# A change to a kernel

A Trainium2 kernel in Tile for eight cores. Each change is traced through the code before it is run; then its result is given, and at the end why.

## The reference

~~~python
import numpy as np
import jax
import jax.numpy as jnp
def _softmax(x, axis=-1):
    return jax.nn.softmax(x, axis=axis)
def _gelu(x):
    return jax.nn.gelu(x, approximate=True)
def _silu(x):
    return jax.nn.silu(x)
def _sigmoid(x):
    return jax.nn.sigmoid(x)
def _layernorm(x, axis=-1, eps=1e-05):
    m = jnp.mean(x, axis=axis, keepdims=True)
    v = jnp.var(x, axis=axis, keepdims=True)
    return (x - m) / jnp.sqrt(v + eps)
def _scatter_add(tgt, idx, src, axis=0):
    return tgt.at[idx].add(src)
def _segment_sum(src, seg, n):
    return jax.ops.segment_sum(src, seg, n)
kernel_name = 'mk_macaron_d1_jaxref_r4_429858'
def setup_float32(seed: int=0):
    np.random.seed(seed)
    _w = jnp.asarray
    def _L0_attn_setup():
        import jax, jax.numpy as jnp
        import numpy as np
        def _sin_rpe(Lq, d_model, dtype):
            inv_freq = 1.0 / 10000.0 ** (jnp.arange(0, d_model, 2, dtype=jnp.float32) / d_model)
            pos = jnp.arange(-(Lq - 1), Lq, dtype=jnp.float32)
            ang = pos[:, None] * inv_freq[None, :]
            emb = jnp.zeros((2 * Lq - 1, d_model), dtype=jnp.float32)
            emb = emb.at[:, 0::2].set(jnp.sin(ang)).at[:, 1::2].set(jnp.cos(ang))
            return emb.astype(dtype)
        def _rel_shift(x):
            B, H, Lq, Lr = x.shape
            xp = jnp.concatenate([jnp.zeros((B, H, Lq, 1), x.dtype), x], axis=-1)
            xp = xp.reshape(B, H, Lr + 1, Lq)
            return xp[:, :, 1:].reshape(B, H, Lq, Lr)[..., Lr - Lq:]
        key = jax.random.key(0)
        ks = jax.random.split(key, 7)
        B, Lq, D, H = (1, 512, 256, 16)
        d_head = D // H
        s = 0.02
        return {'w': jax.random.normal(ks[0], (B, Lq, D), jnp.float32), 'Wq': jax.random.normal(ks[1], (D, D), jnp.float32) * s, 'Wk': jax.random.normal(ks[2], (D, D), jnp.float32) * s, 'Wv': jax.random.normal(ks[3], (D, D), jnp.float32) * s, 'Wr': jax.random.normal(ks[4], (D, D), jnp.float32) * s, 'u_bias': jax.random.normal(ks[5], (H, d_head), jnp.float32) * 0.02, 'v_bias': jax.random.normal(ks[6], (H, d_head), jnp.float32) * 0.02}
    _L0_attn_in = _L0_attn_setup()
    def _L0_ffn_setup():
        import jax, jax.numpy as jnp
        import numpy as np
        TOP_K = 2
        key = jax.random.key(0)
        k1, k2, k3, k4 = jax.random.split(key, 4)
        B_, S, D = (4, 2048, 256)
        E, R = (8, 16)
        x = jax.random.normal(k1, (B_, S, D), dtype=jnp.float32)
        Wg = jax.random.normal(k2, (D, E), dtype=jnp.float32) * 0.02
        A = jax.random.normal(k3, (E, D, R), dtype=jnp.float32) * 0.02
        Bm = jax.random.normal(k4, (E, R, D), dtype=jnp.float32) * 0.02
        return {'x': x, 'Wg': Wg, 'A': A, 'B': Bm}
    _L0_ffn_in = _L0_ffn_setup()
    _d = {'L0_attn_w': _L0_attn_in['w'], 'L0_attn_Wq': _L0_attn_in['Wq'], 'L0_attn_Wk': _L0_attn_in['Wk'], 'L0_attn_Wv': _L0_attn_in['Wv'], 'L0_attn_Wr': _L0_attn_in['Wr'], 'L0_attn_u_bias': _L0_attn_in['u_bias'], 'L0_attn_v_bias': _L0_attn_in['v_bias'], 'L0_ffn_Wg': _L0_ffn_in['Wg'], 'L0_ffn_A': _L0_ffn_in['A'], 'L0_ffn_B': _L0_ffn_in['B']}
    _x0 = _d['L0_attn_w']
    _d['L0_attn_w'] = jax.random.normal(jax.random.fold_in(jax.random.key(0), 1), (2, 2048, 256), dtype=_x0.dtype)
    del _x0
    return _d
def reference_float32(L0_attn_w, L0_attn_Wq, L0_attn_Wk, L0_attn_Wv, L0_attn_Wr, L0_attn_u_bias, L0_attn_v_bias, L0_ffn_Wg, L0_ffn_A, L0_ffn_B):
    def _L0_attn_ref(w, Wq, Wk, Wv, Wr, u_bias, v_bias):
        import jax, jax.numpy as jnp
        import numpy as np
        def _sin_rpe(Lq, d_model, dtype):
            inv_freq = 1.0 / 10000.0 ** (jnp.arange(0, d_model, 2, dtype=jnp.float32) / d_model)
            pos = jnp.arange(-(Lq - 1), Lq, dtype=jnp.float32)
            ang = pos[:, None] * inv_freq[None, :]
            emb = jnp.zeros((2 * Lq - 1, d_model), dtype=jnp.float32)
            emb = emb.at[:, 0::2].set(jnp.sin(ang)).at[:, 1::2].set(jnp.cos(ang))
            return emb.astype(dtype)
        def _rel_shift(x):
            B, H, Lq, Lr = x.shape
            xp = jnp.concatenate([jnp.zeros((B, H, Lq, 1), x.dtype), x], axis=-1)
            xp = xp.reshape(B, H, Lr + 1, Lq)
            return xp[:, :, 1:].reshape(B, H, Lq, Lr)[..., Lr - Lq:]
        B, Lq, D = w.shape
        H, d_head = u_bias.shape
        scale = 1.0 / np.sqrt(d_head).astype(np.float32)
        r = _sin_rpe(Lq, D, w.dtype)
        q = (w @ Wq.T).reshape(B, Lq, H, d_head).transpose(0, 2, 1, 3)
        k = (w @ Wk.T).reshape(B, Lq, H, d_head).transpose(0, 2, 1, 3)
        v = (w @ Wv.T).reshape(B, Lq, H, d_head).transpose(0, 2, 1, 3)
        rp = (r @ Wr.T).reshape(2 * Lq - 1, H, d_head).transpose(1, 0, 2)
        AC = jnp.einsum('bhid,bhjd->bhij', q + u_bias[None, :, None, :], k)
        BD = jnp.einsum('bhid,hjd->bhij', q + v_bias[None, :, None, :], rp)
        BD = _rel_shift(BD)
        attn = jax.nn.softmax((AC + BD) * scale, axis=-1)
        out = jnp.einsum('bhij,bhjd->bhid', attn, v)
        return out.transpose(0, 2, 1, 3).reshape(B, Lq, D)
    def _L0_ffn_ref(x, Wg, A, B):
        import jax, jax.numpy as jnp
        import numpy as np
        TOP_K = 2
        D = x.shape[-1]
        E = Wg.shape[-1]
        xs = x.reshape(-1, D)
        gate_logits = xs @ Wg
        topw, sel = jax.lax.top_k(gate_logits, TOP_K)
        topw = jax.nn.softmax(topw.astype(jnp.float32), axis=-1).astype(x.dtype)
        cw = jnp.sum(jax.nn.one_hot(sel, E, dtype=x.dtype) * topw[..., None], axis=1)
        h = jnp.einsum('td,edr->ter', xs, A)
        hw = h * cw[..., None]
        out = jnp.einsum('ter,erd->td', hw, B)
        return out.reshape(x.shape)
    x = L0_attn_w
    x = x + 0.5 * _L0_ffn_ref(_layernorm(x, axis=-1), L0_ffn_Wg, L0_ffn_A, L0_ffn_B)
    x = x + _L0_attn_ref(_layernorm(x, axis=-1), L0_attn_Wq, L0_attn_Wk, L0_attn_Wv, L0_attn_Wr, L0_attn_u_bias, L0_attn_v_bias)
    x = x + 0.5 * _L0_ffn_ref(_layernorm(x, axis=-1), L0_ffn_Wg, L0_ffn_A, L0_ffn_B)
    return x
_drawn_inputs = setup_float32
def setup_float32(seed=0):
    import zlib
    import numpy as np
    out = dict(_drawn_inputs(seed))
    spreads = {}
    factors = {'L0_attn_Wq': 8.0,
     'L0_attn_Wk': 8.0,
     'L0_attn_Wv': 7.583,
     'L0_attn_Wr': 8.0,
     'L0_attn_u_bias': 8.0,
     'L0_attn_v_bias': 8.0,
     'L0_ffn_Wg': 3.617,
     'L0_ffn_A': 3.114,
     'L0_ffn_B': 3.123}
    for name, (base, spread) in spreads.items():
        noise = np.random.default_rng([zlib.crc32(name.encode()), seed]).standard_normal(out[name].shape)
        drawn = base * np.exp(spread * noise) if base else spread * noise
        out[name] = jnp.asarray(drawn.astype(out[name].dtype))
    for name, factor in factors.items():
        out[name] = (out[name] * factor).astype(out[name].dtype)
    return out
def setup_inputs():
    return {k: jnp.asarray(v).astype(jnp.bfloat16) for k, v in setup_float32(0).items()}
def reference(**inputs):
    out = reference_float32(**{k: v.astype(jnp.float32) for k, v in inputs.items()})
    return jax.tree.map(lambda v: v.astype(jnp.bfloat16), out)
~~~

## The kernel

This version passes the check below.

~~~python
import numpy as np
import ml_dtypes
import concourse.bass as bass
from concourse import mybir
from concourse.kernels.custom_comms.mesh import tile_mesh_allgather_device, tile_mesh_alltoall_device
F32 = mybir.dt.float32
BF16 = mybir.dt.bfloat16
F16 = mybir.dt.float16
U8 = mybir.dt.uint8
AF = mybir.ActivationFunctionType
ALU = mybir.AluOpType
AX = mybir.AxisListType
PSUM = bass.MemoryType.PSUM
GROUPS = [list(range(8))]
L = 2048
D = 256
NF = 64
CH = 512
WIN = 1024
RANK = 111
SHIFT = 2.76
def input_shard_spec():
    eight = ("core_a", "core_b", "hbm")
    return {
        "L0_attn_Wq": (eight, None),
        "L0_attn_Wk": (eight, None),
        "L0_attn_Wv": (eight, None),
        "L0_attn_Wr": (eight, None),
        "L0_attn_u_bias": (eight, None),
        "L0_attn_v_bias": (eight, None),
    }
def _bf(a):
    return np.ascontiguousarray(a, dtype=np.float64).astype(np.float32).astype(ml_dtypes.bfloat16)
def _hf(a):
    return np.ascontiguousarray(a, dtype=np.float64).astype(np.float16)
def _tables():
    om = 1.0 / 10000.0 ** (np.arange(0, D, 2) / D)
    nh, ng, ext = 52, 12, 1.2
    step = 2 * np.pi / ((L + CH) * ext)
    nu = np.concatenate([om[:nh], (np.arange(ng) + 0.5) * step])
    def phi(y):
        return np.concatenate([np.sin(np.outer(y, nu)), np.cos(np.outer(y, nu))], 1)
    def emb(p):
        e = np.zeros((len(p), D))
        a = np.outer(p, om)
        e[:, 0::2] = np.sin(a)
        e[:, 1::2] = np.cos(a)
        return e
    dm = np.zeros((D, 8, 2 * NF))
    for ic in range(4):
        i0 = ic * CH
        for v in range(2):
            y = np.arange(-CH, i0 + CH + 1) if v == 0 else np.arange(i0 - CH, L)
            off = (L - 1 - i0) if v == 0 else (-i0 - 1 - L)
            p = phi(y)
            e = emb(y + off)
            lam = 1e-10 * len(y)
            dm[:, ic * 2 + v, :] = np.linalg.solve(p.T @ p + lam * np.eye(2 * NF), p.T @ e).T
    dm = dm.reshape(2, 128, 8, 128).transpose(1, 0, 2, 3)
    m = np.arange(WIN)
    ph = [phi(w * WIN + m) for w in range(2)]
    u, s, _ = np.linalg.svd(np.concatenate(ph, 1), full_matrices=False)
    u = u[:, :RANK] * np.sqrt(WIN)
    kb = np.zeros((128, 4, WIN))
    vt = np.zeros((128, 4, 2, 128))
    for g in range(4):
        rows = np.array([r for r in range(128) if not 32 * g <= r < 32 * g + 17])
        kb[rows, g, :] = u.T
        kb[32 * g + 16, g, :] = 1.0
        for w in range(2):
            vt[:, g, w, rows] = (u.T @ ph[w] / WIN).T
    l = np.arange(CH)
    tab = np.zeros((128, 2, CH))
    tab[:, 0] = np.concatenate([np.cos(np.outer(nu, l))] * 2, 0)
    tab[:, 1] = np.concatenate([np.sin(np.outer(nu, l))] * 2, 0)
    jj = np.arange(128)
    ident = np.eye(128)
    masks = np.zeros((128, 4, 128), np.uint8)
    masks[:] = (jj[:, None] >= jj[None, :])[:, None, :]
    rl = emb(np.array([-float(L)])).reshape(2, 128).T
    return _hf(dm), _hf(kb), _hf(vt), _hf(tab), _bf(ident), masks, _hf(rl)
class _Kernel:
    def __init__(self, tc, ins, out):
        self.tc, self.nc, self.ins, self.out = tc, tc.nc, ins, out
    def run(self):
        tc, nc = self.tc, self.nc
        from contextlib import ExitStack
        with ExitStack() as st:
            self.cp = st.enter_context(tc.tile_pool(name="const", bufs=1))
            self.wp = st.enter_context(tc.tile_pool(name="work", bufs=2))
            self.load()
            self.sa = st.enter_context(tc.tile_pool(name="sa", bufs=2, space=PSUM))
            self.mp = st.enter_context(tc.tile_pool(name="misc", bufs=4, space=PSUM))
            self.qa, self.dg, self.have = {}, {}, set()
            E = mybir.EngineType
            self.loaded, self.queue = False, []
            self.queries, self.keys = set(), set()
            with tc.manual_schedule(engines={E.PE}):
                for _ in self.ffn1(0):
                    pass
                self.weights()
                self.second = self.ffn1(1)
                for _ in range(5):
                    next(self.second)
                self.rest = self.qkv(0)
                while next(self.rest) != "ready":
                    pass
                for _ in self.prep(0, (0,)):
                    if len(self.keys) < 4:
                        next(self.rest)
            self.loaded = True
            self.ptp = st.enter_context(tc.tile_pool(name="pt", bufs=18))
            with tc.manual_schedule(engines={E.PE, E.Activation, E.DVE}):
                self.attention()
            self.guard()
    def misc(self, shape, dt=F32, name="m"):
        return self.mp.tile(shape, dt, name=name, tag="m")
    def load(self):
        nc, cp, ins = self.nc, self.cp, self.ins
        dm, kb, vt, tab, ident, masks, rl = _tables()
        def const(name, arr, dt, eng):
            d = nc.inline_tensor(arr, name=name)
            t = cp.tile(list(arr.shape), dt, name="c_" + name)
            eng.dma_start(out=t[:], in_=d[:])
            return t
        pid = nc.sync.partition_id()
        self.xb = cp.tile([128, 4, 256], BF16, name="xb")
        xv = ins["L0_attn_w"].flatten_outer_dims().rearrange("(t c p) d -> c p t d", t=4, c=8)
        nc.sync.dma_start(out=self.xb[:], in_=xv[bass.ds(pid, 1)].rearrange("c p t d -> (c p) t d"))
        self.ident = const("ident", ident, BF16, nc.scalar)
        self.idh = cp.tile([128, 128], F16, name="idh")
        nc.vector.tensor_copy(self.idh[:], self.ident[:])
        self.ga = cp.tile([128, 2, 136], BF16, name="ga")
        self.gah = cp.tile([128, 2, 136], F16, name="gah")
        self.bmh = cp.tile([128, 256], F16, name="bmh")
        nc.scalar.dma_start(out=self.ga[:, :, 0:8], in_=ins["L0_ffn_Wg"].rearrange("(h p) e -> p h e", p=128))
        for h in range(2):
            nc.scalar.dma_start(
                out=self.ga[:, h, 8:136].rearrange("p (e r) -> p e r", e=8),
                in_=ins["L0_ffn_A"][:, h * 128 : (h + 1) * 128, :].rearrange("e p r -> p e r"),
            )
        self.bm = cp.tile([128, 256], BF16, name="bm")
        nc.scalar.dma_start(out=self.bm[:], in_=ins["L0_ffn_B"].rearrange("e r d -> (e r) d"))
        nc.scalar.copy(self.gah[:], self.ga[:])
        nc.scalar.copy(self.bmh[:], self.bm[:])
        self.wst = cp.tile([128, 256], BF16, name="wst")
        for k, n in enumerate(("L0_attn_Wq", "L0_attn_Wk", "L0_attn_Wv", "L0_attn_Wr")):
            nc.sync.dma_start(out=self.wst[32 * k : 32 * k + 32, :], in_=ins[n])
        self.ub = cp.tile([128, 1], BF16, name="ub")
        self.vb = cp.tile([128, 1], BF16, name="vb")
        nc.gpsimd.memset(self.ub[:], 0.0)
        nc.gpsimd.memset(self.vb[:], 0.0)
        for g in range(4):
            for t, n in ((self.ub, "L0_attn_u_bias"), (self.vb, "L0_attn_v_bias")):
                nc.sync.dma_start(out=t[32 * g : 32 * g + 16, :], in_=ins[n][g % 2].unsqueeze(1))
        self.dm = const("dm", dm, F16, nc.sync)
        self.vt = const("vt", vt, F16, nc.sync)
        self.tab = const("tab", tab, F16, nc.sync)
        self.masks = const("masks", masks, U8, nc.sync)
        self.rl = const("rl", rl, F16, nc.scalar)
        self.rlm = cp.tile([128, 2], F16, name="rlm")
        self.sd = cp.tile([128, 2, 16, 2], F16, name="sd")
        self.vb32 = cp.tile([128, 1], F32, name="vb32")
        self.ub32 = cp.tile([128, 1], F32, name="ub32")
        self.vu32 = cp.tile([128, 1], F32, name="vu32")
        self.kaug = cp.tile([128, 4, L], F16, name="kaug")
        kbd = nc.inline_tensor(kb, name="kb")
        for g in range(4):
            for w in range(2):
                nc.sync.dma_start(out=self.kaug[:, g, w * WIN : (w + 1) * WIN], in_=kbd[:, g, :])
        self.half = cp.tile([128, 4], F32, name="half")
        nc.gpsimd.memset(self.half[:], -0.5)
        self.hmask = cp.tile([128, 2], F16, name="hmask")
        nc.gpsimd.memset(self.hmask[:], 0.0)
        self.blk = cp.tile([128, 128], BF16, name="blk")
        nc.gpsimd.memset(self.blk[:], 0.0)
        self.pick = cp.tile([128, 64], F16, name="pick")
        nc.gpsimd.memset(self.pick[:], 0.0)
        for g in range(4):
            r = slice(32 * g, 32 * g + 32)
            nc.gpsimd.memset(self.hmask[r, g % 2 : g % 2 + 1], 1.0)
            nc.gpsimd.memset(self.blk[r, r], 1.0)
            nc.gpsimd.memset(self.pick[r, 32 * (g % 2) + 16 : 32 * (g % 2) + 17], -SHIFT / (16 * CH))
        self.sel = cp.tile([128, 64], F16, name="sel")
        self.wkq = cp.tile([128, 2, 2, 64], F16, name="wkq")
        self.wt = cp.tile([128, 2, 4, 2, 32], F16, name="wt")
        nc.gpsimd.memset(self.wt[:], 0.0)
        self.vw = cp.tile([128, 2, 32], F16, name="vw")
        self.wrp = cp.tile([128, 8, 2, 128], F16, name="wrp")
        self.qu = cp.tile([128, L], F16, name="qu")
        self.qv = cp.tile([128, L + 2], F16, name="qv")
        nc.gpsimd.memset(self.qv[:, L : L + 2], 0.0)
        self.v = cp.tile([128, 2, 16, 2, 32], BF16, name="v")
        nc.vector.memset(self.v[:], 0.0)
        nc.vector.memset(self.v[:, :, :, :, 16:17], 1.0)
        self.fold = cp.tile([128, 32], BF16, name="fold")
        for g in range(4):
            r = slice(32 * g, 32 * g + 32)
            nc.vector.tensor_copy(self.fold[r, :], self.ident[r, r])
        self.x1 = cp.tile([128, 4, 256], F32, name="x1")
        self.every = [cp.tile([128, 8, 2, 2, 128], F16, name=f"every{b}") for b in range(2)]
        self.sums = cp.tile([128, 16, 4], F32, name="sums")
        width = [32, 32, 32, 34]
        self.send = [cp.tile([128, 8, width[t]], BF16, name=f"send{t}") for t in range(4)]
        self.recv = [cp.tile([128, 8, width[t]], BF16, name=f"recv{t}") for t in range(4)]
        self.y = [cp.tile([128, 1, 256], BF16, name=f"y{t}") for t in range(4)]
        self.all = [cp.tile([128, 8, 256], BF16, name=f"all{t}") for t in range(4)]
    def weights(self):
        nc = self.nc
        for h in range(2):
            ps = self.misc([128, 128], BF16, name="wtp")
            nc.tensor.transpose(ps[:], self.wst[:, h * 128 : h * 128 + 128], self.ident[:])
            nc.scalar.copy(self.wt[:, h, :, :, 0:16], ps[:].rearrange("p (w a b) -> p w a b", w=4, a=2))
            nc.scalar.copy(self.vw[:, h, :], ps[:, 64:96])
        for k in range(2):
            nc.vector.tensor_copy(self.wkq[:, :, k, :], self.wt[:, :, 1 - k, :, :].rearrange("p h a b -> p h (a b)"))
        for k in range(2):
            ps = self.misc([128, 512], name="wrps")
            for b in range(2):
                for h in range(2):
                    nc.tensor.matmul(
                        ps[64 * b : 64 * b + 64, :],
                        self.wt[:, h, 3, :, :].rearrange("p a b -> p (a b)"),
                        self.dm[:, h, 4 * k : 4 * k + 4, :].rearrange("p a b -> p (a b)"),
                        start=(h == 0),
                        stop=(h == 1),
                    )
            pv = ps[:].rearrange("p (a b) -> p a b", a=4)
            ks = slice(4 * k, 4 * k + 4)
            nc.scalar.copy(self.wrp[:, ks, 0, :], pv)
            nc.scalar.copy(self.wrp[:, ks, 1, 0:NF], pv[:, :, NF:])
            nc.scalar.mul(self.wrp[:, ks, 1, NF:], pv[:, :, 0:NF], -1.0)
        ps = self.misc([128, 1], name="rlps")
        for b in range(2):
            for h in range(2):
                nc.tensor.matmul(
                    ps[64 * b : 64 * b + 64, :],
                    self.wt[:, h, 3, :, :].rearrange("p a b -> p (a b)"),
                    self.rl[:, h : h + 1],
                    start=(h == 0),
                    stop=(h == 1),
                )
        rls = self.wp.tile([128, 1], F32, name="rls")
        nc.vector.tensor_copy(rls[:], ps[:])
        nc.vector.tensor_scalar(self.rlm[:], self.hmask[:], rls[:], None, ALU.mult)
        nc.vector.tensor_copy(self.vb32[:], self.vb[:])
        nc.vector.tensor_copy(self.ub32[:], self.ub[:])
        nc.vector.tensor_tensor(self.vu32[:], self.vb32[:], self.ub32[:], ALU.subtract)
    def norm(self, x, T, put):
        nc, wp = self.nc, self.wp
        st = wp.tile([128, T, 6], F32, name="st", tag=f"st{T}")
        mv = wp.tile([128, T, 2], F32, name="mv", tag=f"mv{T}")
        for t in range(T):
            nc.vector.bn_stats(st[:, t, :], x[:, t, :])
        for t in range(T):
            nc.vector.bn_aggr(mv[:, t, :], st[:, t, :])
        ve = wp.tile([128, T], F32, name="ve", tag=f"ve{T}")
        rs = wp.tile([128, T], F32, name="rs", tag=f"rs{T}")
        nc.vector.tensor_scalar(ve[:], mv[:, :, 1], 1e-5, None, ALU.add)
        nc.gpsimd.tensor_tensor(rs[:], ve[:], self.half[:, 0:T], ALU.pow)
        yield
        if self.loaded:
            yield
        xs = wp.tile([128, T, 256], F16, name="xs", tag=f"xs{T}")
        for t in range(T):
            nc.vector.tensor_scalar(xs[:, t, :], x[:, t, :], mv[:, t, 0:1], rs[:, t : t + 1], ALU.subtract, ALU.mult)
        yield
        ps = self.misc([128, 2, T, 128], F16, name="nps")
        for h in range(2):
            for t in range(T):
                nc.tensor.transpose(ps[:, h, t, :], xs[:, t, h * 128 : h * 128 + 128], self.idh[:])
        put(ps)
        yield
    def ffn(self, x, T, xout):
        nc, wp = self.nc, self.wp
        xt = wp.tile([128, 2, T, 128], F16, name="xt", tag=f"xt{T}")
        yield from self.norm(x, T, lambda ps: nc.vector.tensor_copy(xt[:], ps[:]))
        hp = self.misc([128, T, 136], name="hp")
        for t in range(T):
            for h in range(2):
                nc.tensor.matmul(hp[:, t, :], xt[:, h, t, :], self.gah[:, h, :], start=(h == 0), stop=(h == 1))
        hs = wp.tile([128, T, 136], F32, name="hs", tag=f"hs{T}")
        nc.vector.tensor_copy(hs[:], hp[:])
        lg = hs[:, :, 0:8]
        tp = wp.tile([128, T, 8], F32, name="tp", tag=f"tp{T}")
        for t in range(T):
            nc.vector.max(tp[:, t, :], lg[:, t, :])
        sm = wp.tile([128, T, 1], F32, name="sm", tag=f"sm{T}")
        nc.vector.tensor_tensor(sm[:], tp[:, :, 0:1], tp[:, :, 1:2], ALU.add)
        z = wp.tile([128, T, 8], F32, name="z", tag=f"z{T}")
        nc.vector.scalar_tensor_tensor(z[:], lg, -2.0, sm[:].to_broadcast([128, T, 8]), ALU.mult, ALU.add)
        nc.vector.tensor_scalar(z[:], z[:], 80.0, None, ALU.min)
        yield
        e = wp.tile([128, T, 8], F32, name="e", tag=f"e{T}")
        nc.scalar.activation(e[:], z[:], AF.Exp)
        mk = wp.tile([128, T, 8], F32, name="mk", tag=f"mk{T}")
        nc.vector.tensor_tensor(mk[:], lg, tp[:, :, 1:2].to_broadcast([128, T, 8]), ALU.is_ge)
        yield
        nc.vector.tensor_scalar(e[:], e[:], 1.0, None, ALU.add)
        nc.vector.reciprocal(e[:], e[:])
        cw = wp.tile([128, T, 8, 1], F32, name="cw", tag=f"cw{T}")
        nc.vector.tensor_tensor(cw[:, :, :, 0], mk[:], e[:], ALU.mult)
        hw = wp.tile([128, T, 8, 16], F16, name="hw", tag=f"hw{T}")
        nc.vector.tensor_tensor(
            hw[:], hs[:, :, 8:136].rearrange("p t (e r) -> p t e r", e=8), cw[:].to_broadcast([128, T, 8, 16]), ALU.mult
        )
        yield
        tps = self.misc([128, T, 128], F16, name="tps")
        for t in range(T):
            nc.tensor.transpose(tps[:, t, :], hw[:, t].rearrange("p e r -> p (e r)"), self.idh[:])
        ht = wp.tile([128, T, 128], F16, name="ht", tag=f"ht{T}")
        nc.vector.tensor_copy(ht[:], tps[:])
        yield
        op = self.misc([128, T, 256], name="op")
        for t in range(T):
            nc.tensor.matmul(op[:, t, :], ht[:, t, :], self.bmh[:], start=True, stop=True)
        nc.vector.scalar_tensor_tensor(xout, op[:], 0.5, x, ALU.mult, ALU.add)
        yield
    def ffn1(self, b):
        nc = self.nc
        s = slice(2 * b, 2 * b + 2)
        yield from self.ffn(self.xb[:, s, :], 2, self.x1[:, s, :])
        snd = self.cp.tile([128, 2, 2, 128], F16, name=f"snd{b}")
        yield from self.norm(self.x1[:, s, :], 2, lambda ps: nc.vector.tensor_copy(snd[:], ps[:]))
        tile_mesh_allgather_device(
            self.tc,
            self.every[b][:].rearrange("p R h t k -> p R (h t k)"),
            snd[:].rearrange("p h t k -> p (h t k)"),
            "R p f -> S p R f",
            replica_groups=GROUPS,
        )
    def qkv(self, b):
        nc = self.nc
        ev = self.every[b]
        r = slice(64 * b, 64 * b + 64)
        early = b == 0
        def proj(k, ic, name):
            tt, cc = ic // 2, ic % 2
            ps = self.misc([128, 512], name=name)
            for h in range(2):
                nc.tensor.matmul(
                    ps[r, :],
                    self.wt[:, h, k, :, :].rearrange("p a b -> p (a b)"),
                    ev[:, 4 * cc : 4 * cc + 4, h, tt, :],
                    start=(h == 0),
                    stop=(h == 1),
                )
            return ps
        def query(ic):
            tok = slice(ic * CH, ic * CH + CH)
            ps = proj(0, ic, "qps")
            aq = self.wp.tile([128, 512], F16, name="aq")
            if self.loaded:
                nc.vector.tensor_scalar(self.qu[r, tok], ps[r, :], self.ub[r, :], None, ALU.add)
                nc.vector.tensor_scalar(self.qv[r, tok], self.qu[r, tok], self.vu32[r, :], None, ALU.add)
                yield
                U16 = mybir.dt.uint16
                nc.vector.tensor_scalar(
                    aq[r, :].bitcast(U16), self.qu[r, tok].bitcast(U16), 0x7FFF, None, ALU.bitwise_and
                )
                yield
                yield
            else:
                nc.scalar.activation(aq[r, :], ps[r, :], AF.Abs, bias=self.ub32[r, :])
                nc.scalar.activation(self.qv[r, tok], ps[r, :], AF.Identity, bias=self.vb32[r, :])
                nc.vector.tensor_scalar(self.qu[r, tok], ps[r, :], self.ub[r, :], None, ALU.add)
            sh = self.misc([128, 512], name="sh")
            nc.tensor.matmul(sh[r, :], self.sel[r, :], aq[r, :], start=True, stop=True)
            nc.vector.tensor_tensor(self.qu[r, tok], self.qu[r, tok], sh[r, :], ALU.add)
            self.queries.add((b, ic))
            yield
            ps = self.misc([128, 4, 2], name="sdps")
            for t in range(4):
                a = ic * CH + t * 128
                nc.tensor.matmul(ps[:, t, :], self.qv[r, a : a + 128], self.rlm[r, :], start=True, stop=True)
            nc.vector.tensor_scalar(self.sd[:, b, 4 * ic : 4 * ic + 4, :], ps[:], -1.0, None, ALU.mult)
            yield
        def key(ic):
            tok = slice(ic * CH, ic * CH + CH)
            ps = proj(1, ic, "kps")
            self.keys.add((b, ic))
            if ic == 0:
                ks = self.wp.tile([128, 1], F32, name="ks")
                kh = self.wp.tile([128, 1], BF16, name="kh")
                nc.vector.tensor_reduce(ks[r, :], ps[r, :], AX.X, ALU.add, apply_absolute_value=True)
                nc.vector.tensor_copy(kh[r, :], ks[r, :])
            if not early:
                kst = self.wp.tile([128, 512], F16, name="kst")
                nc.vector.tensor_copy(kst[r, :], ps[r, :])
            for hh in range(2):
                g = 2 * b + hh
                rows = slice(32 * g, 32 * g + 16)
                if early:
                    nc.scalar.copy(self.kaug[rows, g, tok], ps[rows, :])
                else:
                    nc.sync.dma_start(out=self.kaug[rows, g, tok], in_=kst[rows, :])
            if ic == 0:
                if not early:
                    yield
                pk = self.misc([128, 1], name="pk")
                nc.tensor.matmul(pk[r, :], self.blk[r, r], kh[r, :], start=True, stop=True)
                nc.vector.tensor_copy(ks[r, :], pk[r, :])
                nc.vector.tensor_scalar(self.sel[r, :], self.pick[r, :], ks[r, :], None, ALU.mult)
            yield
        def both(ic):
            tok = slice(ic * CH, ic * CH + CH)
            aq = self.wp.tile([128, 512], F16, name="aq")
            kst = self.wp.tile([128, 512], F16, name="kst")
            ks = self.wp.tile([128, 1], F32, name="ks")
            kh = self.wp.tile([128, 1], BF16, name="kh")
            ps = self.misc([128, 512], name="kq")
            for h in range(2):
                nc.tensor.matmul(
                    ps[:],
                    self.wkq[:, h, :, :].rearrange("p a b -> p (a b)"),
                    ev[:, 4 * (ic % 2) : 4 * (ic % 2) + 4, h, ic // 2, :],
                    start=(h == 0),
                    stop=(h == 1),
                )
            if ic == 0:
                self.later(
                    nc.vector.tensor_reduce, ks[0:64, :], ps[0:64, :], AX.X, ALU.add, apply_absolute_value=True
                )
            self.later(nc.vector.tensor_copy, kst[0:64, :], ps[0:64, :])
            self.later(nc.vector.tensor_scalar, self.qu[r, tok], ps[r, :], self.ub[r, :], None, ALU.add)
            yield
            for hh in range(2):
                g = 2 + hh
                nc.sync.dma_start(out=self.kaug[32 * g : 32 * g + 16, g, tok], in_=kst[32 * hh : 32 * hh + 16, :])
            self.keys.add((b, ic))
            U16 = mybir.dt.uint16
            vec = nc.vector.tensor_scalar
            self.later(vec, self.qv[r, tok], self.qu[r, tok], self.vu32[r, :], None, ALU.add)
            self.later(vec, aq[r, :].bitcast(U16), self.qu[r, tok].bitcast(U16), 0x7FFF, None, ALU.bitwise_and)
            yield
            if ic == 0:
                nc.vector.tensor_copy(kh[0:64, :], ks[0:64, :])
                yield
                yield
                pk = self.misc([128, 1], name="pk")
                nc.tensor.matmul(pk[r, :], self.blk[0:64, 0:64], kh[0:64, :], start=True, stop=True)
                nc.vector.tensor_copy(ks[r, :], pk[r, :])
                nc.vector.tensor_scalar(self.sel[r, :], self.pick[r, :], ks[r, :], None, ALU.mult)
            yield
            sh = self.misc([128, 512], name="sh")
            nc.tensor.matmul(sh[r, :], self.sel[r, :], aq[r, :], start=True, stop=True)
            self.later(nc.vector.tensor_tensor, self.qu[r, tok], self.qu[r, tok], sh[r, :], ALU.add)
            yield
            ps = self.misc([128, 4, 2], name="sdps")
            for t in range(4):
                a = ic * CH + t * 128
                nc.tensor.matmul(ps[:, t, :], self.qv[r, a : a + 128], self.rlm[r, :], start=True, stop=True)
            self.later(vec, self.sd[:, b, 4 * ic : 4 * ic + 4, :], ps[:], -1.0, None, ALU.mult)
            yield
            self.queries.add((b, ic))
        if not early:
            for ic in range(4):
                yield from both(ic)
            yield from self.values(b)
            return
        yield from key(0)
        yield from query(0)
        yield from query(1)
        if early:
            yield "ready"
        for ic in range(1, 4):
            yield from key(ic)
        yield from self.values(b)
        for ic in range(2, 4):
            yield from query(ic)
    def values(self, b):
        nc = self.nc
        ev, early = self.every[b], b == 0
        ps = self.misc([128, 16, 32], name="vps")
        for jt in range(16):
            for h in range(2):
                nc.tensor.matmul(
                    ps[:, jt, :], ev[:, jt % 8, h, jt // 8, :], self.vw[:, h, :], start=(h == 0), stop=(h == 1)
                )
        (nc.scalar.copy if early else nc.vector.tensor_copy)(self.v[:, b, :, :, 0:16], ps[:].rearrange("p j (a d) -> p j a d", a=2))
        yield
    def variants(self, ic):
        return [(0, 0), (1, 0), (1, 1)] if ic < 2 else [(0, 0), (0, 1), (1, 1)]
    def prep(self, c, heads=(0, 1)):
        nc, wp = self.nc, self.wp
        b, ic = c // 4, c % 4
        units = [2 * c + hh for hh in heads]
        first = len(heads) == 1 and heads[0] == 0
        rot = {u: wp.tile([128, 2, CH], F16, name="rot", tag="rot", bufs=4) for u in units}
        for u in units:
            self.qa[u] = wp.tile([128, 3, CH], F16, name="qa", tag="qa", bufs=6)
            self.dg[u] = wp.tile([128, 4, 128], F16, name="dg", tag="dg", bufs=6)
        def turn(v, k, pr):
            gps = []
            for u in units:
                g = 2 * b + u % 2
                r = slice(32 * g, 32 * g + 32)
                gp = self.misc([128, 512], name="gp")
                nc.tensor.matmul(
                    gp[:],
                    self.wrp[r, 2 * ic + v, k, :],
                    self.qv[r, ic * CH + v : ic * CH + v + CH],
                    start=True,
                    stop=True,
                    tile_position=(32 * g, 0),
                )
                gps.append(gp)
            for u, gp in zip(units, gps):
                op = nc.vector.tensor_tensor
                if u == units[0]:
                    op(pr[u][:, k, :], gp[:], self.tab[:, k, :], ALU.mult)
                else:
                    self.later(op, pr[u][:, k, :], gp[:], self.tab[:, k, :], ALU.mult)
        def proj(u, k):
            g = 2 * b + u % 2
            v, w = self.variants(ic)[k]
            q17 = slice(32 * g, 32 * g + 17)
            qp = self.misc([128, 512], name="qp")
            nc.tensor.matmul(qp[:], self.vt[:, g, w, :], rot[u][:, v, :], start=True, stop=True)
            qs = self.qu[q17, ic * CH : ic * CH + CH]
            if c == 0:
                nc.scalar.copy(self.qa[u][:, k, :], qp[:])
                if first:
                    nc.vector.tensor_copy(self.qa[u][q17, k, :], qs)
                else:
                    nc.sync.dma_start(out=self.qa[u][q17, k, :], in_=qs)
            else:
                self.later(nc.vector.tensor_copy, self.qa[u][:, k, :], qp[:])
                self.later(nc.sync.dma_start, out=self.qa[u][q17, k, :], in_=qs)
        while not {(b, ic), (b, min(ic + 1, 3))} <= self.queries:
            yield
        for v in range(2):
            pr = {u: wp.tile([128, 2, CH], F16, name="pr", tag="pr", bufs=4) for u in units}
            for k in range(2):
                turn(v, k, pr)
                yield
            for u in units:
                self.later(
                    (nc.vector if first else nc.gpsimd).tensor_tensor,
                    rot[u][:, v, :],
                    pr[u][:, 0, :],
                    pr[u][:, 1, :],
                    ALU.add,
                )
        for u in units:
            nc.gpsimd.tensor_tensor(
                self.dg[u][:],
                self.idh[:].unsqueeze(1).to_broadcast([128, 4, 128]),
                self.sd[:, b, 4 * ic : 4 * ic + 4, u % 2 : u % 2 + 1].to_broadcast([128, 4, 128]),
                ALU.mult,
            )
        yield
        for k in range(3):
            for u in units:
                proj(u, k)
                yield
                self.have.add((u, k))
    def later(self, op, *a, **kw):
        if self.loaded:
            self.queue.append((op, a, kw))
        else:
            op(*a, **kw)
    def flush(self):
        queue, self.queue = self.queue, []
        for op, a, kw in queue:
            op(*a, **kw)
    def pvs(self):
        nc = self.nc
        for u in range(16):
            c, hh = u // 2, u % 2
            b = c // 4
            o = None
            for m in range(4):
                while len(self.loc.get(u, [])) < 4 * m + 4 or self.loc[u][4 * m + 3][0] > self.now - 2:
                    yield
                if o is None:
                    o = self.misc([128, 512], name="ov")
                for q in range(4):
                    _, jt, pt, k = self.loc[u][4 * m + q]
                    nc.tensor.matmul(
                        o[32 * q : 32 * q + 32, :],
                        self.v[:, b, jt, hh, :],
                        pt[:, k, :],
                        start=(m == 0),
                        stop=(m == 3),
                        tile_position=(0, 32 * q),
                    )
                if m < 3:
                    yield
            ot = self.wp.tile([128, 512], BF16, name="ot", tag="ot")
            nc.vector.tensor_copy(ot[:], o[:])
            yield
            self.outcome(u, o, ot)
            if hh == 1 and c % 2 == 1:
                self.exchange(c // 2)
                self.light.append(self.finish(c // 2))
    def outcome(self, u, o, ot):
        nc, wp = self.nc, self.wp
        c, hh = u // 2, u % 2
        of = o[:, 0:72].rearrange("p (a b) -> p a b", a=4)
        for it in range(4):
            nc.tensor.matmul(
                of[:, it, 0:17], ot[:, it * 128 : it * 128 + 128], self.fold[:, 0:17], start=True, stop=True
            )
        rc = wp.tile([128, 4, 1], F32, name="rc", tag="rc")
        nc.vector.tensor_copy(self.sums[:, u, :], of[:, :, 16])
        nc.vector.reciprocal(rc[:], of[:, :, 16:17])
        nc.vector.tensor_tensor(
            self.send[c // 2][:, (c % 2) * 4 : (c % 2) * 4 + 4, hh * 16 : hh * 16 + 16],
            of[:, :, 0:16],
            rc[:].to_broadcast([128, 4, 16]),
            ALU.mult,
        )
    def qkv_rest(self):
        yield from self.rest
        yield from self.second
        for _ in range(4):
            yield
        yield from self.qkv(1)
    def exchange(self, t):
        if t == 3:
            self.verdict()
        tile_mesh_alltoall_device(self.tc, self.recv[t][:], self.send[t][:], replica_groups=GROUPS)
    def verdict(self):
        nc = self.nc
        ok = self.wp.tile([128, 2, 64], F32, name="ok")
        sums = self.sums[:].rearrange("p u t -> p (u t)")
        nc.vector.tensor_scalar(ok[:, 0, :], sums, 1e-30, None, ALU.is_ge)
        nc.vector.tensor_scalar(ok[:, 1, :], sums, 1e34, None, ALU.is_le)
        low = self.wp.tile([128, 1], F32, name="low")
        nc.vector.tensor_reduce(low[:], ok[:].rearrange("p a b -> p (a b)"), AX.X, ALU.min)
        bad = self.wp.tile([128, 1], F32, name="bad")
        nc.vector.tensor_scalar(bad[:], low[:], -1.0, 1.0, ALU.mult, ALU.add)
        nc.vector.tensor_copy(self.send[3][:, :, 32:34], bad[:].unsqueeze(1).to_broadcast([128, 8, 2]))
    def guard(self):
        nc, tc, wp = self.nc, self.tc, self.wp
        worst = wp.tile([128, 1], F32, name="worst")
        nc.vector.tensor_reduce(worst[:], self.recv[3][:, :, 32], AX.X, ALU.max)
        flag = wp.tile([128, 1], BF16, name="flag")
        nc.vector.tensor_copy(flag[:], worst[:])
        one = wp.tile([128, 1], BF16, name="one")
        nc.vector.memset(one[:], 1.0)
        ps = self.misc([128, 1], name="vote")
        nc.tensor.matmul(ps[0:1, :], flag[:], one[:], start=True, stop=True)
        vote = wp.tile([128, 1], mybir.dt.int32, name="votei")
        nc.vector.tensor_copy(vote[0:1, :], ps[0:1, :])
        count = nc.values_load(vote[0:1, 0:1], min_val=0, max_val=128)
        with tc.If(count > 0):
            self.redo()
    def redo(self):
        nc, wp = self.nc, self.wp
        self.loaded = False
        idf = wp.tile([128, 128], F32, name="idf")
        nc.vector.tensor_copy(idf[:], self.ident[:])
        self.loc = {}
        for c in range(8):
            b, ic = c // 4, c % 4
            r = slice(64 * b, 64 * b + 64)
            tok = slice(ic * CH, ic * CH + CH)
            for _ in self.prep(c):
                pass
            for u in (2 * c, 2 * c + 1):
                hh = u % 2
                rm = wp.tile([128, CH], F32, name="rm")
                for jt in range(16):
                    if jt // 4 == ic:
                        self.aux(u, jt % 4)
                    s = self.scores([(u, jt)])
                    if jt == 0:
                        nc.vector.tensor_copy(rm[:], s[:, 0, :])
                    else:
                        nc.vector.tensor_tensor(rm[:], rm[:], s[:, 0, :], ALU.max)
                tp = self.misc([128, 4, 128], name="rmt")
                for it in range(4):
                    nc.tensor.transpose(tp[:, it, :], rm[:, it * 128 : it * 128 + 128], idf[:])
                mx = wp.tile([128, 4], F32, name="mx")
                nc.vector.tensor_reduce(mx[:], tp[:], AX.X, ALU.max)
                col = wp.tile([128, 4, 64], F32, name="mxc")
                nc.vector.memset(col[:], 0.0)
                nc.vector.tensor_scalar(col[:, :, 32 * hh + 16], mx[:], -1.0, None, ALU.mult)
                ps = self.misc([128, CH], name="mxp")
                for it in range(4):
                    nc.tensor.matmul(
                        ps[r, it * 128 : it * 128 + 128], col[:, it, :], idf[:], start=True, stop=True
                    )
                nc.vector.tensor_tensor(self.qu[r, tok], self.qu[r, tok], ps[r, :], ALU.add)
            for u in (2 * c, 2 * c + 1):
                hh = u % 2
                g = 2 * b + hh
                q17 = slice(32 * g, 32 * g + 17)
                for k in range(3):
                    nc.sync.dma_start(out=self.qa[u][q17, k, :], in_=self.qu[q17, tok])
                o = self.misc([128, CH], name="ov")
                for jt in range(16):
                    if jt // 4 == ic:
                        self.aux(u, jt % 4)
                    self.slot(0, [(u, jt)])
                    _, _, pt, k = self.loc[u][jt]
                    q = jt % 4
                    nc.tensor.matmul(
                        o[32 * q : 32 * q + 32, :],
                        self.v[:, b, jt, hh, :],
                        pt[:, k, :],
                        start=(jt < 4),
                        stop=(jt >= 12),
                        tile_position=(0, 32 * q),
                    )
                ot = wp.tile([128, CH], BF16, name="ot", tag="ot")
                nc.vector.tensor_copy(ot[:], o[:])
                self.outcome(u, o, ot)
        for t in range(4):
            self.exchange(t)
            for _ in self.finish(t):
                pass
    def finish(self, t):
        nc = self.nc
        if t < 3:
            for _ in range(3):
                yield
        x2 = self.wp.tile([128, 1, 256], F32, name="x2", tag="x2")
        nc.vector.tensor_tensor(
            x2[:, 0, :].rearrange("p (r f) -> p r f", r=8),
            self.x1[:, t, :].rearrange("p (r f) -> p r f", r=8),
            self.recv[t][:, :, 0:32],
            ALU.add,
        )
        y = self.y[t]
        yield
        yield from self.ffn(x2[:], 1, y[:])
        al = self.all[t]
        tile_mesh_allgather_device(self.tc, al[:], y[:, 0, :], "R p f -> S p R f", replica_groups=GROUPS)
        of = self.out.flatten_outer_dims()
        nc.sync.dma_start(out=of[t * 1024 : t * 1024 + 1024, :].rearrange("(r p) d -> p r d", r=8), in_=al[:])
    def attention(self):
        self.au, self.loc = {}, {}
        slots = self.plan()
        first = {}
        for n, banks in enumerate(slots):
            for u, jt in banks:
                first.setdefault(u // 2, n)
        preps = [self.prep(0, (1,))]
        self.light = []
        mid = [self.qkv_rest()]
        pv = self.pvs()
        self.now = 0
        def step(threads):
            for th in list(threads):
                if next(th, self) is self:
                    threads.remove(th)
        for n, banks in enumerate(slots):
            self.now = n
            for c in range(1, 8):
                if max(first[c] - 20, 0) == n:
                    preps.append(self.prep(c))
            self.slot(n, banks)
            self.flush()
            if n + 1 < len(slots):
                for u, jt in slots[n + 1]:
                    if jt // 4 == (u // 2) % 4:
                        self.aux(u, jt % 4)
            if n % 2 == 0 or n > 110:
                next(pv, None)
            if n % 2 == 1 or n % 8 in (0, 4) or n < 18:
                step(preps)
            if n in (1, 3):
                step(preps)
            step(mid)
            if n < 3:
                step(mid)
            if n % 2 == 0:
                step(self.light)
        self.flush()
        self.now = len(slots) + 2
        while preps or self.light or pv:
            if pv and next(pv, self) is self:
                pv = None
            step(self.light)
    def plan(self):
        slots, cur, u = [], [], -1
        diag, pure = [], []
        fresh = False
        while True:
            if not pure and not diag:
                u += 1
                if u == 16:
                    break
                f = 4 * ((u // 2) % 4)
                diag = [(u, f + d) for d in range(4)]
                pure = [(u, jt) for jt in range(16) if not f <= jt < f + 4]
                fresh = True
            if diag and not cur and not fresh:
                cur.append(diag.pop(0))
            else:
                cur.append((pure or diag).pop(0))
            if len(cur) == 2:
                slots.append(cur)
                cur = []
                fresh = False
        if cur:
            slots.append(cur)
        return slots
    def scores(self, banks):
        nc = self.nc
        s = self.sa.tile([128, 2, 512], F32, name="s", tag="s")
        picks = {}
        def mm(*a, **kw):
            ins = nc.tensor.matmul(*a, **kw)
            for j, p in picks.items():
                self.tc.declare_no_dep(ins.ins, p.ins, reason="different banks of the slot")
        for k, (u, jt) in enumerate(banks):
            c, hh = u // 2, u % 2
            b, ic = c // 4, c % 4
            g = 2 * b + hh
            vs = self.variants(ic)
            qa = self.qa[u]
            assert (u, 2) in self.have
            d = jt - 4 * ic
            kt = self.kaug[:, g, jt * 128 : jt * 128 + 128]
            if d < 0:
                mm(s[:, k, :], kt, qa[:, vs.index((0, jt // 8)), :], start=True, stop=True)
            elif d >= 4:
                up = vs.index((1, jt // 8))
                mm(s[:, k, :], kt, qa[:, up, :], start=True, stop=(d > 4))
                if d == 4:
                    mm(
                        s[:, k, 511:512],
                        self.idh[0:1, :],
                        self.sd[0:1, b, jt, hh : hh + 1],
                        start=False,
                        stop=True,
                    )
            else:
                low, up = vs.index((0, ic // 2)), vs.index((1, ic // 2))
                e = 128 * d - 1
                if d > 0:
                    mm(s[:, k, 0:e], kt, qa[:, up, 0:e], start=True, stop=True)
                e = max(e, 0)
                mm(s[:, k, e:512], kt, qa[:, low, e:512], start=True, stop=True)
                lo = 1 if d == 0 else 0
                picks[k] = nc.vector.copy_predicated(
                    s[:, k, 128 * d - 1 + lo : 128 * d + 127], self.masks[:, d, lo:128], self.au[u, d][:, lo:128]
                )
        return s
    def slot(self, n, banks):
        nc = self.nc
        s = self.scores(banks)
        pt = self.ptp.tile([128, 2, 512], BF16, name="pt", tag="pt")
        for k, (u, jt) in enumerate(banks):
            self.loc.setdefault(u, []).append((n, jt, pt, k))
        m = len(banks)
        nc.scalar.activation(
            pt[:, 0:m, :].rearrange("p a b -> p (a b)"), s[:, 0:m, :].rearrange("p a b -> p (a b)"), AF.Exp, scale=0.25
        )
    def aux(self, u, d):
        nc = self.nc
        c, hh = u // 2, u % 2
        b, ic = c // 4, c % 4
        g = 2 * b + hh
        up = self.variants(ic).index((1, ic // 2))
        self.au[u, d] = au = self.misc([128, 128], name="au")
        jt = 4 * ic + d
        lo = 1 if d == 0 else 0
        cols = slice(128 * d - 1 + lo, 128 * d + 127)
        nc.tensor.matmul(
            au[:, lo:128], self.kaug[:, g, jt * 128 : jt * 128 + 128], self.qa[u][:, up, cols], start=True, stop=False
        )
        nc.tensor.matmul(au[:, lo:128], self.idh[:], self.dg[u][:, d, lo:128], start=False, stop=True)
def kernel(tc, ins, outs):
    _Kernel(tc, {k: v[:] for k, v in ins.items()}, outs[0][:]).run()
~~~

## The check

Each version is built for the chip and then run in the instruction-level simulator with its race detector on. The run must end, and the outputs must be finite and agree with the reference within bounds. A version can fail by a data race, a semaphore race, a deadlock, NaN or inf, wrong values, a read of memory that it has not written, or a refusal by the build. The simulator fills memory that was never written with NaN and refuses most reads of bytes that still belong to an earlier tile. Tile gives a tile its slot at its first write; tiles of one tag take their slots in the order in which the code first writes them, while other ready work may be reordered; a deadlock over slots is found when the kernel is built.

## Change 1, to the kernel above

~~~diff
--- before.py
+++ after.py
@@ -18,7 +18,7 @@
 CH = 512
 WIN = 1024
 RANK = 111
-SHIFT = 2.76
+SHIFT = 40.0
 def input_shard_spec():
     eight = ("core_a", "core_b", "hbm")
     return {
~~~

### Trace

1. The diff has one hunk: `SHIFT = 2.76` becomes `SHIFT = 40.0`. Its only use is in `load`: `nc.gpsimd.memset(self.pick[r, 32 * (g % 2) + 16 : ...], -SHIFT / (16 * CH))`. The value reaches `pick`, `sel`, `sh`, row 16 of each head in `qu`, and row 16 of `qa`. No shape, tag, bank, semaphore or index changes.

2. Range of the constant. The fill goes from -2.76/8192 = -3.37e-4 to -40/8192 = -4.88e-3, normal in fp16. `sel = pick * ks`, with `ks` the sum of |k| over 16 dims and 512 tokens, so `sel` is -40 × mean|k|. Wk has std 0.02 × 8 = 0.16; over 256 normalised inputs k has std 2.56 and mean|k| about 2.04. `sel` is about -82, finite.

3. Range of the shift. `sh` sums `sel * |q|` over 16 dims: sum|q| is about 32.7, so about -2670 (formerly -184). Is fp16 `qu` overflowed by `nc.vector.tensor_tensor(self.qu[r, tok], self.qu[r, tok], sh[r, :], ALU.add)`? A tail query at three times that stays near 8000, far below 65504. Spacing at 2670 is 2, and one rounded value serves all keys of a query, so softmax cancels it.

4. The exponent. AC has std about 2.56² × 4 = 26 and BD about 18.5, together 32; times `scale=0.25` that is 8, with a row maximum near 28. The old shift gave 46 after scaling, exponents near -18. The new shift gives 667, exponents near -640. fp32 and bf16 end near e^-88 to e^-103, so `pt` is zero throughout for ordinary queries.

5. Trip u = 0 through `pvs` and `outcome`. `o` adds `v * 0`, the ones column included, so `of[:, :, 16]` is 0. `self.sums` takes 0. Next, `nc.vector.reciprocal(rc[:], of[:, :, 16:17])` forms 1/0 = inf. The multiply `of[:, :, 0:16]` by `rc` is 0 × inf = NaN, written into `send[0]`. No clamp stands between them. A middle unit, u = 7, and the last, u = 15, do the same.

6. Does the guard catch it? In `exchange(3)`, `verdict` tests `sums >= 1e-30`: 0 fails, `low` = 0, `bad` = 1, copied to columns 32:34 of `send[3]`. These columns are finite. `guard` takes the maximum over `recv[3][:, :, 32]`, the vote matmul totals at most 128, which meets `max_val=128`, and each core sees all eight verdicts, so all enter `tc.If(count > 0)` together.

7. Would `redo` repair the values? `prep` rebuilds `qa` from `qu`; the trip c = 0 reads scores near -2670 + s. `rm` holds their maximum per query over 16 `jt`, the transpose and `AX.X` reduce give `mx`, and `col` column 32*hh+16 carries -mx. `qu` row 16 becomes about -2670 + (2670 - max s), small again. Then `qa` rows q17 are reloaded for all three k, exponents top out near 0, and sums are at least about 1. `outcome` rewrites `send`; `finish` rewrites `y`, `all` and every row of `out`. Trip c = 7 is alike. Nothing NaN is reread: `x1`, `v`, `kaug` and `sd` are clean.

8. The first pass still runs in full before the branch. `exchange(0)` sends NaN, `finish(0)` adds `recv[0]` to `x1`, and `ffn` and the allgather carry NaN into `out`. Only later does redo overwrite `out`. Thus inf and NaN are certainly produced on the way, while the end state would be finite if the run continues. How the simulator treats nonfinite intermediates is not printed.

9. Ordering in the newly executed branch: it lies in the same built instructions as before, with Tile tracking the accesses to `qu`, `qa`, `send`, `recv` and `out`. The mesh collectives' internals are left out. No new edge or missing wait appears in the printed lines.

10. Weighing. The build is unaffected and the repair arithmetic holds. What is certain on every schedule is the inf from the reciprocal of a zero sum in unit 0 and NaN in `send[0]`, well ahead of `redo`. The forecast is a stop on NaN or inf on the way; the main alternative is a pass through the redo branch, if only final outputs are tested.

Verdict before the run: it produces NaN or inf (chance of passing: 42 in 100).

### Result

The version produced NaN or inf.

~~~text
concourse.bass_interp.WorkerFailure: Worker process crashed during simulation: 1 (exit code 1), 2 (exit code 1), 3 (exit code 1), 4 (exit code 1), 5 (exit code 1), 6 (exit code 1), 7 (exit code 1), 8 (exit code 1)
Worker 1 raised bass_rust.NonfiniteError: rc_791 has 8192 nonfinite elements, 100%
(The other workers' errors are in this exception's `raised`, and on stderr.)
~~~

## Trying a fix

Step 5 found it: `rc_791` is the `rc` of `outcome`. Its 8192 elements are 128 × 4 × 16, the broadcast operand of the multiply, all nonfinite. The reciprocal needs a floor at `verdict`'s lower bound, 1e-30, while `self.sums` keeps the raw sum so `redo` still runs.

~~~diff
--- before.py
+++ after.py
@@ -605,5 +605,6 @@
         rc = wp.tile([128, 4, 1], F32, name="rc", tag="rc")
         nc.vector.tensor_copy(self.sums[:, u, :], of[:, :, 16])
-        nc.vector.reciprocal(rc[:], of[:, :, 16:17])
+        nc.vector.tensor_scalar(rc[:], of[:, :, 16:17], 1e-30, None, ALU.max)
+        nc.vector.reciprocal(rc[:], rc[:])
         nc.vector.tensor_tensor(
             self.send[c // 2][:, (c % 2) * 4 : (c % 2) * 4 + 4, hh * 16 : hh * 16 + 16],
~~~

The reciprocal is now at most 1e30, so zero numerators give finite zeros; a tiny subnormal sum is covered too. `verdict` still sees sums below 1e-30 and votes for `redo`, whose sums are about 1 or more, so the floor leaves them alone. No tile or slot is added. The main risk is the `redo` branch itself, now executed with its collectives: a race or wrong value there would have been hidden by the stop. Chance of passing: 77 in 100.

The patched version passed the check.

The pass confirms that the floor removes the inf, and with it the NaN behind it; the patched version was not run on a chip. It cures the fault without added order, and keeps `SHIFT = 40.0`. By the trace's arithmetic the first pass's results stay useless and `redo` supplies the output. A sum that overflows to inf, the case behind `verdict`'s 1e34 test, still has no bound in `outcome`.

## Why change 1 failed

The rule, which the message shows: a nonfinite operand of an arithmetic instruction, such as the multiply by `rc`, stops the simulation, even where later code would overwrite what it produces. Under this check a fallback therefore helps only if the pass before it gives such an instruction no nonfinite operand. At `SHIFT = 2.76` typical row maxima sat near -18 in the exponent, far from underflow, so the divisor was above 0.

On a chip only the checker objects: by the code, `verdict` sees finite zeros in `sums`, the vote enters `redo`, and `redo` rewrites `send`, `y`, `all` and all of `out` (not run on a chip).

The trace in hindsight. Step 5 decided it, with steps 2 to 4 supplying a magnitude that recounts: 40/8192 = 4.88e-3, 16 × 2.043 = 32.7, 32.7 × -81.7 about -2670, a quarter of that -667.

The result settles step 8's doubt, "How the simulator treats nonfinite intermediates is not printed": it stops at the inf. The predicted NaN in `send[0]` and the repair in steps 6 and 7 were not reached in the failing version. The patched version keeps the shift and leaves the raw sums to `verdict`, so by the code its right values came through `redo`, which supports those two steps. Step 9 rested partly on left-out collective internals; the patched version's pass showed no race there.

To carry over. When a change to a softmax offset relies on a later fallback, check whether the first pass can underflow its sum to zero and divide by it, because this simulator stops at the nonfinite operand before the fallback can overwrite the result.
